# A change to a kernel

A Trainium2 kernel in raw Bass. Each change is traced through the code before it is run; then its result is given, and at the end why.

## The inputs

The reference program's inputs, by name, type and shape:

~~~text
x: float32 [3125, 256]
src: int32 [50000]
dst: int32 [50000]
edge_type_2: int32 [50000]
edge_weight: float32 [50000]
L0_gnn_W1: float32 [256, 256]
L0_gnn_W2: float32 [256, 256]
L1_gnn_W_rel: float32 [2, 256, 256]
L1_gnn_b_rel: float32 [2, 256]
L1_gnn_W_ih: float32 [1024, 256]
L1_gnn_b_ih: float32 [1024]
L1_gnn_b_hh: float32 [1024]
L1_gnn_W1: float32 [128, 256]
L1_gnn_b1: float32 [128]
L1_gnn_W2: float32 [128, 128]
L1_gnn_b2: float32 [128]
L1_gnn_W3: float32 [256, 128]
L1_gnn_b3: float32 [256]
~~~

## The kernel

This version passes the check below. Parts that the changes do not touch are left out, as marked.

~~~python
from contextlib import ExitStack
import numpy as np
import concourse.bass as bass
from concourse import mybir
F32 = mybir.dt.float32
I32 = mybir.dt.int32
ALU = mybir.AluOpType
ACT = mybir.ActivationFunctionType
AX_X = mybir.AxisListType.X
XY = mybir.AxisListType.XY
P = 128
N_NODES = 3125
N_EDGES = 50000
D = 256
K = D // P
CHUNKS = -(-N_NODES // P)
NODES = CHUNKS * P
LAST_ROWS = N_NODES - (CHUNKS - 1) * P
TILES = -(-N_EDGES // P)
BLOCK = 8
BLOCKS = -(-TILES // BLOCK)
COLS = BLOCKS * BLOCK
ROUND = 2 * BLOCK
ROUNDS = TILES // ROUND
TAIL = TILES - ROUNDS * ROUND
BUILD_AT = 2
SPAN = 32
# ... lines 28 to 34 stand in the diff
EPS = 1e-5
# ... lines 36 to 39 left out
GATHER_ROUNDS = 20
GATHERED = GATHER_ROUNDS * ROUND
BUILT = COLS - GATHERED
GROUP = 12
BUILD_GROUPS = BUILT // GROUP
GROUP_ROUNDS = 3
# ... lines 46 to 49 left out
APPLY_WIDTH = 2
# ... lines 51 to 58 stand in the diff
PAD_REL = REL
def build(nc, x, src_t, dst_t, dst_seq, rel_t, weight_t, w_prop1, w_prop2, w_rel_t, b_rel_cols, b_rel_row,
          w_ih_t, b_ih_cols, b_hh_cols, w_mlp1, b_mlp1, w_mlp2, b_mlp2, w_mlp3, b_mlp3, out):
    with ExitStack() as ctx:
        def sb(name, shape, dt=F32):
            return ctx.enter_context(nc.sbuf_tensor(name, shape, dt))
        def bank(name):
            return ctx.enter_context(nc.psum_tensor(name, [P, 512], F32))
        def sem(name):
            return ctx.enter_context(nc.semaphore(name))
# ... lines 69 to 74 stand in the diff
        part = sb("part", [P, CHUNKS, P])
# ... lines 76 to 104 left out
        zeros = sb("zeros", [P, K, P])
        ones = sb("ones", [P, P])
        identity = sb("identity", [P, P])
# ... lines 108 to 113 left out
        w_prop = [sb("w_prop1_sb", [P, K, D]), sb("w_prop2_sb", [P, K, D])]
# ... lines 115 to 125 left out
        w3 = sb("w3_sb", [HALF, D])
# ... lines 127 to 134 stand in the diff
        mean_var = sb("mean_var", [P, CHUNKS, 2])
        std = sb("std", [P, CHUNKS])
        rstd = sb("rstd", [P, CHUNKS])
# ... lines 138 to 145 stand in the diff
        cell = two_turned("cell", [P, K])
        cell_tanh = two_turned("cell_tanh", [P, K])
# ... lines 148 to 150 left out
        tile_ps = [bank(f"tile_ps{i}") for i in range(max(BANKS))]
        group_ps = tile_ps[BANKS[0]:BANKS[0] + 2]
        iota_ps = bank("iota_ps")
        ps_a, ps_b, ps_c = ([bank(f"ps_{n}"), tile_ps[i]] for i, n in enumerate("abc"))
# ... lines 155 to 170 left out
        table_stored = [sem(f"table_stored{p}") for p in range(PROPS)]
        staged = [sem(f"staged{h}") for h in range(2)]
        gathered = [sem(f"gathered{s}") for s in range(ROUND)]
        hot_ready, sel_ready, product_done, added = (
            sem("hot_ready"), sem("sel_ready"), sem("product_done"), sem("added"))
        wide_staged, wide_gathered, wide_sel, wide_product, wide_added = (
# ... lines 177 to 182 stand in the diff
            sem("operands_ready"), sem("built"), sem("accumulated"), sem("group_applied"), sem("group_added"),
            sem("group_cleared"))
        rows_ready = sem("rows_ready")
        x2_ready, bn_ready, stats_ready, std_ready, rstd_ready, shift_ready, hidden_ready = (
            sem("x2_ready"), sem("bn_ready"), sem("stats_ready"), sem("std_ready"), sem("rstd_ready"),
            sem("shift_ready"), sem("hidden_ready"))
# ... lines 189 to 200 left out
        def settle(eng):
            eng.sem_inc(settled, 1)
        def chunk_cols(c):
            return acc[:, :, bass.ds(c * P, P)]
        def chunk_nodes(c):
# ... lines 206 to 223 stand in the diff
            for g in range(GROUPS):
                sp.dma_start(nodes[:, g * GC * D:(g + 1) * GC * D].rearrange("p (c f) -> p c f", f=D),
                             x.rearrange("(c p) f -> p c f", p=P)[:, g * GC:(g + 1) * GC, :]).then_inc(x_in[g], 16)
                if g == 0:
                    sp.dma_start(dst_i[:, :], dst_t).then_inc(dst_in, 16)
            sp.dma_start(seq_i[:, :], dst_seq).then_inc(seq_in, 16)
            for to, of in ((src_idx, src_t), (weight, weight_t), (rel_i, rel_t)):
                sp.dma_start(to[:, :], of).then_inc(edges_in, 16)
            def stage(p, i, half):
                index = msg_idx if p == 2 else src_idx
                sp.dma_start(idx_stage[:, half * BLOCK:(half + 1) * BLOCK],
# ... lines 235 to 241 stand in the diff
            for g in range(GROUPS):
                a, b = g * GC, (g + 1) * GC
                sp.wait_ge(group_hidden, g + 1)
                if SHARES[g]:
                    sp.wait_ge(group_scaled, sum(SHARES[:g + 1]))
# ... lines 247 to 255 left out
            with sp.If(disordered == 0):
                for p in range(PROPS):
                    if p > 0:
                        for half in range(2):
                            indices_read(p, 0, half)
# ... lines 261 to 271 stand in the diff
                sp.wait_ge(staged[0], 16)
                sp.wait_ge(msg_ready, 1)
                for p in range(PROPS):
                    index = msg_idx if p == 2 else src_idx
                    with sp.Fori(0, TILES) as j:
                        sp.dma_start(idx_stage[:, 0:1], index[:, bass.ds(j, 1)]).then_inc(wide_staged, 16)
# ... lines 278 to 281 left out
        def _(pool):
# ... lines 283 to 312 left out
            def round_(p, i, first, tiles):
# ... lines 314 to 320 stand in the diff
                    gather(p, s, gathered[s])
            disordered = path(pool)
            with pool.If(disordered == 0):
# ... lines 324 to 332 stand in the diff
                    table_complete(p)
                    with pool.Fori(0, TILES) as j:
                        pool.wait_ge(wide_staged, (j + (TILES * p + 1)) * 16)
# ... lines 336 to 339 left out
        def _(dve):
# ... lines 341 to 459 left out
            def add_tile(p, i, s, start):
                dve.wait_ge(product_done, i * ROUND + (FIRST_TILE[p] + s + 1))
                if p > 0 or s > 0 or not isinstance(i, int) or i > 0:
                    dve.wait_ge(added, i * ROUND + (FIRST_TILE[p] + s))
                window = acc[:, :, bass.ds(start, SPAN)]
                own = (s % SIDE) * SPAN
# ... lines 466 to 475 stand in the diff
                dve.wait_ge(bn_ready, c + 1)
# ... lines 477 to 483 stand in the diff
                nc.vector.scalar_tensor_tensor(out=shift[0:n, v:v + 1], in0=mean_var[0:n, v, 0:1], scalar=-1.0,
                                               in1=rstd[0:n, v:v + 1], op0=ALU.mult, op1=ALU.mult)\
                    .then_inc(shift_ready, 1)
# ... lines 487 to 504 left out
            def chunk_step(p, c, s):
                if p == 1:
                    if s == 9:
                        residual(c)
                    if s == 10:
                        norm_scale(c)
                if p == 2:
                    if s == 13:
                        cell_state(c)
                    if s == 14:
                        lstm_out(c)
                    if s == 2:
                        result(c)
            def whole_chunk(p, c):
                for s in (*range(BLOCK, ROUND), *range(BLOCK)):
                    chunk_step(p, c, s)
# ... lines 521 to 530 stand in the diff
                    cell_state(b)
                    lstm_out(b)
                    result(a)
                    result(b)
# ... lines 535 to 541 left out
            def accumulate(u, n, place):
# ... lines 543 to 548 left out
                nc.vector.tensor_tensor(window, group_ps[n % 2][:, 0:CHUNKS * NARROW]
                                        .rearrange("p (c n) -> p c n", n=NARROW), window, ALU.add)\
                    .then_inc(accumulated, 1)
            def places(u, n):
                _, found = nc.values_load_multi_w_load_instructions(
# ... lines 554 to 568 stand in the diff
                if q == AHEAD - 1:
                    starts_of[:] = places(u, 0)
                    operands(u, q)
                if q in BUILD_STEPS and q > BUILD_STEPS[0]:
                    n = BUILD_STEPS.index(q)
                    if n - 1 == GROUP // 2:
                        starts_of[:] = places(u, GROUP // 2)
                    accumulate(u, n - 1, starts_of[(n - 1) % (GROUP // 2)])
                    if n + AHEAD - 1 < GROUP:
                        operands(u, n + AHEAD - 1)
# ... lines 579 to 585 stand in the diff
                        starts = first_destinations(2 * i + s // BLOCK)
                    add_tile(p, i, s, starts[s % BLOCK])
                    if s == BUILD_AT and tiles == ROUND:
                        build_block(p, 2 * i + 1, 1)
                    if s == BLOCK + BUILD_AT and not (p == 0 and isinstance(i, int) and i == GATHER_ROUNDS - 1):
                        build_block(p, 2 * i + 2, 0)
# ... lines 592 to 599 stand in the diff
            dve.wait_ge(iota_ready, 2)
            dve.wait_ge(const_made, 3)
            disordered = path(dve)
            with dve.If(disordered == 0):
# ... lines 604 to 613 left out
                for p in range(1, PROPS):
                    dve.wait_ge(acc_cleared, CHUNKS * p)
                    build_block(p, 0, 0)
                    round_(p, 0, None, None, ROUND)
# ... lines 618 to 626 stand in the diff
                gate_bias()
# ... lines 628 to 633 left out
                for p in range(PROPS):
# ... lines 635 to 637 left out
                    with dve.Fori(0, TILES) as j:
                        with dve.Fori(0, CHUNKS) as w:
# ... lines 640 to 644 left out
                            nc.vector.tensor_tensor(chunk_cols(w), pair(tile_ps[0]), chunk_cols(w), ALU.add)\
                                .then_inc(wide_added, 1)
# ... lines 647 to 655 stand in the diff
            nc.scalar.activation(first_root[:, :], eps[:, :], ACT.Sqrt).then_inc(settled, 1)
# ... lines 657 to 662 left out
            for g in range(GROUPS):
# ... lines 664 to 670 left out
                last.then_inc(group_hidden, 1)
            act.wait_ge(const_made, 3)
            def take_sums(p, c):
                nc.scalar.activation(sums[:], chunk_cols(c), ACT.Copy).then_inc(sums_ready[p], 1)
                if p < PROPS - 1:
# ... lines 676 to 689 stand in the diff
                if shared:
                    buffer_free(1, c)
                act.wait_ge(dense_done, c + 1)
                settle(act)
# ... lines 694 to 715 stand in the diff
                        q = r * K + m
                        done = nc.scalar.activation(rel1_t[v][:, r, m, 0:n], ps[:, m * P:m * P + n], ACT.Relu,
# ... lines 718 to 733 stand in the diff
                        (ps_a, gate_i, 0, ACT.Sigmoid), (ps_b, gate_g, 2, ACT.Tanh),
# ... lines 735 to 755 left out
            def store_result(c):
                v, n = work(c)
# ... lines 758 to 770 stand in the diff
                    message_rows(c)
                if p == 2:
                    gates(c)
                    tanh_cell(c)
                    mlp_first(c)
                    mlp_second(c)
# ... lines 777 to 794 stand in the diff
                    mlp_first(a)
                    tanh_cell(b)
                    mlp_second(a)
                    mlp_first(b)
# ... lines 799 to 804 stand in the diff
                nc.scalar.activation(hid[0:rows_n, c, :], late_bank(n)[0:rows_n, 0:D], ACT.Copy)\
                    .then_inc(rows_ready, 1)
                act.wait_ge(rows_ready, n + 1)
                act.dma_start(table[1][c * P:c * P + rows_n, :], hid[0:rows_n, c, :]).then_inc(table_stored[1], 16)
# ... lines 809 to 815 stand in the diff
                        c = u * GROUP_ROUNDS + q
# ... lines 817 to 826 stand in the diff
                    nc.scalar.activation(chunk_cols(c), zeros[:], ACT.Copy).then_inc(acc_cleared, 1)
                for p in range(1, PROPS):
                    if p == 2:
# ... lines 830 to 850 stand in the diff
            pe.wait_ge(edge_step, 1)
            nc.tensor.matmul(ps_a[0][:, 0:COLS], ones[0:1, :], dst_f[0:1, :], start=True, stop=True)\
# ... lines 853 to 857 left out
            def tile(p, i, s):
# ... lines 859 to 865 stand in the diff
                for k in range(K):
                    last = nc.tensor.matmul(tile_ps[s % BANKS[p]][:, k * P:(k + 1) * P], rows[:, s, k * P:(k + 1) * P],
# ... lines 868 to 901 stand in the diff
                for k in range(K):
                    last = nc.tensor.matmul(cols, rel1_t[v][:, r, k, 0:n], w_rel[:, r, k, :], start=False,
                                            stop=(k == K - 1))
                last.then_inc(rel2_done, 1)
            def gate_product(c, t):
                v, n = work(c)
                ps, gate = ((ps_a[v], 0), (ps_b[v], 2), (ps_c[v], 3))[t]
                if t == 0:
                    wait_for_sums(c, 2)
                for m in range(K):
# ... lines 912 to 918 stand in the diff
                pe.wait_ge(lstm_ready, c + 1)
                for k in range(K):
                    last = nc.tensor.matmul(ps_a[v][:, 0:n], w1[:, k, :], lstm_t[v][:, k, 0:n], start=(k == 0),
                                            stop=(k == K - 1))
                last.then_inc(mlp1_done, 1)
# ... lines 924 to 934 left out
            def chunk_step(p, c, s):
                if p < 2 and s == 8:
                    apply(c, p)
                if p == 1:
                    if s == 13:
                        turn(c)
                    if s == 15:
                        rel_first(c, 0)
                    if s == 0:
                        rel_first(c, 1)
                    if s == 1:
                        rel_second(c, 0)
                    if s == 2:
                        rel_second(c, 1)
                if p == 2:
                    if s == 8:
                        gate_product(c, 0)
                    if s == 10:
                        gate_product(c, 1)
                    if s == 12:
                        gate_product(c, 2)
                    if s == 15:
                        mlp_first(c)
                    if s == 0:
                        mlp_second(c)
                    if s == 1:
                        mlp_third(c)
            def whole_chunk(p, c):
                for s in (*range(BLOCK, ROUND), *range(BLOCK)):
                    chunk_step(p, c, s)
            def tail_step(p, s):
# ... lines 966 to 1005 stand in the diff
                    pe.wait_ge(group_added, u + 1)
                if n >= 2:
                    pe.wait_ge(accumulated, u * GROUP + (n - 1))
                nc.tensor.matmul(group_ps[n % 2][:, 0:CHUNKS * NARROW], weighted_lo[:, n % AHEAD, :],
                                 keyed[:, n % AHEAD, :, :], start=True, stop=True).then_inc(built, 1)
            def build_steps(u, q):
                if q in BUILD_STEPS:
                    build(u, BUILD_STEPS.index(q))
                if q == APPLY_STEP:
# ... lines 1015 to 1025 stand in the diff
                for k in range(K):
                    last = nc.tensor.matmul(late_bank(n)[0:rows_n, 0:D], acc[:, k, c * P:c * P + rows_n],
                                            w_prop[0][:, k, :], start=(k == 0), stop=(k == K - 1))
                last.then_inc(dense_done, 1)
            def first_round_(i, u, q):
                for s in range(ROUND):
                    tile(0, i, s)
# ... lines 1033 to 1044 stand in the diff
            with pe.If(disordered == 0):
# ... lines 1046 to 1048 left out
                pe.wait_ge(group_scaled, sum(SHARES))
# ... lines 1050 to 1053 left out
                for s in range(ROUND):
                    tile(0, GATHER_ROUNDS - 1, s)
                    if s in LATE_STEPS:
                        n = LATE_STEPS[s]
                        if n == len(BUILT_CHUNKS):
                            pe.wait_ge(added, (GATHER_ROUNDS - 1) * ROUND + MARGIN)
                        late_apply(SUM_CHUNKS + n, LATE_CHUNKS[n])
                pe.wait_ge(added, GATHERED)
                for n in range(len(LATE_STEPS), len(LATE_CHUNKS)):
                    late_apply(SUM_CHUNKS + n, LATE_CHUNKS[n])
# ... lines 1064 to 1073 stand in the diff
                    with pe.Fori(0, TILES) as j:
                        pe.wait_ge(wide_gathered, (j + (TILES * p + 1)) * 16)
                        settle(pe)
                        with pe.Fori(0, CHUNKS) as w:
                            pe.wait_ge(wide_sel, (j + TILES * p) * CHUNKS + w + 1)
                            for k in range(K):
                                last = nc.tensor.matmul(tile_ps[0][:, k * P:(k + 1) * P],
# ... lines 1081 to 1090 stand in the diff
    from concourse.bass_utils import run_bass_kernel_spmd
# ... lines 1092 to 1132 left out
~~~

## The check

Each version is built for the chip and then run in the instruction-level simulator with its race detector on. The run must end, and the outputs must be finite and agree with the reference within bounds. A version can fail by a data race, a semaphore race, a deadlock, NaN or inf, wrong values, a read of memory that it has not written, or a refusal by the build. The simulator fills memory that was never written with NaN and refuses most reads of bytes that still belong to an earlier tile.

## Change 1, to the kernel above

~~~diff
--- before.py
+++ after.py
@@ -28,7 +28,7 @@
 SIDE = P // SPAN
 MARGIN = BLOCK
 LAST_MARGIN = 4
-BANKS = (2, 4, 4)
+BANKS = (2, 2, 4)
 PROPS = 3
 REL = 2
 HALF = D // 2
@@ -51,8 +51,16 @@
 GROUP_ADD_STEP = 46
 SUM_CHUNKS = BUILD_GROUPS * GROUP_ROUNDS
 assert BUILD_GROUPS * GROUP == BUILT and BUILD_GROUPS * GROUP_ROUNDS == GATHER_ROUNDS - 2
-FIRST_TILE = (0, GATHERED, GATHERED + TILES)
-FIRST_BLOCK = (0, GATHERED // BLOCK, GATHERED // BLOCK + BLOCKS)
+KEPT = 2
+KEPT_FIRST = GATHERED + (BUILD_GROUPS - KEPT) * GROUP
+KEPT_ROUNDS = KEPT_FIRST // ROUND
+KEPT_STEPS = (8, 44)
+PIECES = 5
+TRIO = KEPT_ROUNDS - 1
+assert KEPT_ROUNDS * ROUND == KEPT_FIRST and TRIO == CHUNKS - 3
+FIRST_TILE = (0, GATHERED, GATHERED + KEPT_FIRST)
+FIRST_BLOCK = (0, GATHERED // BLOCK, GATHERED // BLOCK + KEPT_FIRST // BLOCK + 1)
+ROUNDS_OF = (GATHER_ROUNDS, KEPT_ROUNDS, ROUNDS)
 BUILT_CHUNKS = tuple(range(SUM_CHUNKS + 3, CHUNKS))
 LATE_CHUNKS = (*BUILT_CHUNKS, SUM_CHUNKS, SUM_CHUNKS + 1, SUM_CHUNKS + 2)
 LATE_STEPS = {**{n: n for n in range(len(BUILT_CHUNKS))}, MARGIN + 1: len(BUILT_CHUNKS)}
@@ -69,6 +77,7 @@
         table = [nc.dram_tensor("table_hidden", (NODES, D), F32, kind="Internal").ap(),
                  nc.dram_tensor("table_mid", (N_NODES, D), F32, kind="Internal").ap(),
                  nc.dram_tensor("table_messages", (REL * N_NODES, D), F32, kind="Internal").ap()]
+        kept_parts = nc.dram_tensor("kept_parts", (KEPT * P, CHUNKS * P), F32, kind="Internal").ap()
         nodes = sb("nodes", [P, CHUNKS * D])
         acc = sb("acc", [P, K, NODES + P])
         hid = sb("hid", [P, CHUNKS, D])
@@ -127,8 +136,8 @@
         b3 = sb("b3_sb", [1, D])
         def two(name, shape):
             return [sb(f"{name}{v}", shape) for v in range(2)]
-        def two_turned(name, shape):
-            return [sb(f"{name}{v}", [*shape, n]) for v, n in enumerate((P, LAST_ROWS))]
+        def two_turned(name, shape, second=LAST_ROWS):
+            return [sb(f"{name}{v}", [*shape, n]) for v, n in enumerate((P, second))]
         sums = sb("sums", [P, K, P])
         out_rows = two("out_rows", [P, REL, D])
         bn = sb("bn", [P, CHUNKS, 6])
@@ -138,8 +147,8 @@
         shift = sb("shift", [P, CHUNKS])
         centred = sb("centred", [P, D])
         hidden = two("hidden", [P, D])
-        hidden_t = two_turned("hidden_t", [P, K])
-        rel1_t = two_turned("rel1_t", [P, REL, K])
+        hidden_t = two_turned("hidden_t", [P, K], P)
+        rel1_t = two_turned("rel1_t", [P, REL, K], P)
         gate_i = two_turned("gate_i", [P, K])
         gate_g = two_turned("gate_g", [P, K])
         gate_o = two_turned("gate_o", [P, K])
@@ -177,6 +186,7 @@
             sem("wide_staged"), sem("wide_gathered"), sem("wide_sel"), sem("wide_product"), sem("wide_added"))
         sums_ready = [sem(f"sums_ready{p}") for p in range(PROPS)]
         acc_cleared, dense_done = sem("acc_cleared"), sem("dense_done")
+        part_kept, part_in, hid_in = sem("part_kept"), sem("part_in"), sem("hid_in")
         seq_ready, steps_ready = sem("seq_ready"), sem("steps_ready")
         split_step, split_ready = sem("split_step"), sem("split_ready")
         operands_ready, built, accumulated, group_applied, group_added, group_cleared = (
@@ -206,18 +216,23 @@
             return nodes[:, bass.ds(c * D, D)]
         def pair(ps):
             return ps[:, 0:K * P].rearrange("p (k n) -> p k n", k=K)
-        def rounds_of(p):
-            return GATHER_ROUNDS if p == 0 else ROUNDS
-        def uses_before(p, extra):
-            return (0, GATHER_ROUNDS, GATHER_ROUNDS + ROUNDS + (1 if extra else 0))[p]
+        def uses_before(p):
+            return sum(ROUNDS_OF[:p])
         def is_last(c):
             return isinstance(c, int) and c == CHUNKS - 1
-        def work(c):
-            return (1, LAST_ROWS) if is_last(c) else (0, P)
+        def direct(c, p):
+            return is_last(c) or (p == 1 and isinstance(c, int) and c >= TRIO)
+        def work(c, p=None):
+            n = LAST_ROWS if is_last(c) else P
+            if p == 1:
+                return (1 if isinstance(c, int) and c == TRIO + 1 else 0), n
+            return (1 if is_last(c) else 0), n
+        def applied_bank(c, p):
+            return tile_ps[3] if p == 1 and is_last(c) else ps_a[work(c, p)[0]]
         def late_bank(n):
             return (ps_a[0], ps_b[0], ps_c[0])[(n - (SUM_CHUNKS - 1)) % 3]
-        def sums_of(c, k):
-            return acc[:, k, (CHUNKS - 1) * P:N_NODES] if is_last(c) else sums[:, k, :]
+        def sums_of(c, k, p):
+            return acc[:, k, c * P:c * P + work(c, p)[1]] if direct(c, p) else sums[:, k, :]
         block = ctx.enter_context(nc.Block())
         @block.sync
         def _(sp):
@@ -235,7 +250,17 @@
                              index[:, bass.ds((2 * i + half) * BLOCK, BLOCK)]).then_inc(staged[half], 16)
             def indices_read(p, rounds, half):
                 for s in range(half * BLOCK, (half + 1) * BLOCK):
-                    sp.wait_ge(gathered[s], (rounds + uses_before(p, s < TAIL)) * 16)
+                    sp.wait_ge(gathered[s], (rounds + uses_before(p)) * 16)
+            def load_table():
+                step = SUM_CHUNKS // 3
+                for a in range(0, SUM_CHUNKS, step):
+                    sp.dma_start(hid[:, a:a + step, :], table[1][a * P:(a + step) * P, :]
+                                 .rearrange("(c p) f -> p c f", p=P)).then_inc(hid_in, 16)
+            def load_part(g):
+                step = CHUNKS // PIECES
+                for a in range(0, CHUNKS, step):
+                    sp.dma_start(part[:, a:a + step, :], kept_parts[g * P:(g + 1) * P, a * P:(a + step) * P]
+                                 .rearrange("p (c n) -> p c n", n=P)).then_inc(part_in, 16)
             sp.wait_ge(edges_in, 48)
             for half in range(2):
                 stage(0, 0, half)
@@ -261,11 +286,28 @@
                             if p == 2 and half == 0:
                                 sp.wait_ge(msg_ready, 1)
                             stage(p, 0, half)
-                    with sp.Fori(1, rounds_of(p)) as i:
+                    first = 1
+                    if p == 1:
+                        sp.wait_ge(table_stored[1], CHUNKS * 16)
+                        sp.wait_ge(group_cleared, BUILD_GROUPS + 1)
+                        load_table()
+                        load_part(0)
+                        first = 2 + GROUP_ROUNDS + 1
+                        with sp.Fori(1, first - 1) as i:
+                            for half in range(2):
+                                indices_read(p, i, half)
+                                stage(p, i, half)
+                        indices_read(p, first - 1, 0)
+                        stage(p, first - 1, 0)
+                        sp.wait_ge(group_applied, BUILD_GROUPS + 1)
+                        load_part(1)
+                        indices_read(p, first - 1, 1)
+                        stage(p, first - 1, 1)
+                    with sp.Fori(first, ROUNDS_OF[p]) as i:
                         for half in range(2):
                             indices_read(p, i, half)
                             stage(p, i, half)
-                    if p > 0:
+                    if p == 2:
                         indices_read(p, ROUNDS, 0)
                         stage(p, ROUNDS, 0)
             with sp.Else():
@@ -314,7 +356,7 @@
                 for s in range(tiles):
                     if s % BLOCK == 0:
                         half = s // BLOCK
-                        pool.wait_ge(staged[half], (i + (uses_before(p, half * BLOCK < TAIL) + 1)) * 16)
+                        pool.wait_ge(staged[half], (i + (uses_before(p) + 1)) * 16)
                     if s % 4 == 0 and not first:
                         pool.wait_ge(product_done, i * ROUND + (FIRST_TILE[p] - ROUND + min(s + 4, tiles)))
                         settle(pool)
@@ -324,9 +366,9 @@
                 for p in range(PROPS):
                     table_complete(p)
                     round_(p, 0, True, ROUND)
-                    with pool.Fori(1, rounds_of(p)) as i:
+                    with pool.Fori(1, ROUNDS_OF[p]) as i:
                         round_(p, i, False, ROUND)
-                    if p > 0:
+                    if p == 2:
                         round_(p, ROUNDS, False, TAIL)
             with pool.Else():
                 for p in range(PROPS):
@@ -466,10 +508,10 @@
                 nc.vector.tensor_tensor(window, pair(tile_ps[s % BANKS[p]])[:, :, own:own + SPAN], window, ALU.add)\
                     .then_inc(added, 1)
             def residual(c):
-                v, n = work(c)
+                v, n = work(c, 1)
                 x_rows = chunk_nodes(c)[0:n, :]
                 dve.wait_ge(dense_done, c + (CHUNKS + 1))
-                nc.vector.tensor_tensor(x_rows, ps_a[v][0:n, 0:D], x_rows, ALU.add).then_inc(x2_ready, 1)
+                nc.vector.tensor_tensor(x_rows, applied_bank(c, 1)[0:n, 0:D], x_rows, ALU.add).then_inc(x2_ready, 1)
                 dve.wait_ge(x2_ready, c + 1)
                 settle(dve)
                 nc.vector.bn_stats(bn[0:n, v, :], x_rows).then_inc(bn_ready, 1)
@@ -477,7 +519,7 @@
                 settle(dve)
                 nc.vector.bn_aggr(mean_var[0:n, v, :], bn[0:n, v, :]).then_inc(stats_ready, 1)
             def norm_scale(c):
-                v, n = work(c)
+                v, n = work(c, 1)
                 dve.wait_ge(std_ready, c + 1)
                 nc.vector.reciprocal(rstd[0:n, v:v + 1], std[0:n, v:v + 1]).then_inc(rstd_ready, 1)
                 dve.wait_ge(rstd_ready, c + 1)
@@ -521,10 +563,9 @@
             def last_chunks(p):
                 a, b = CHUNKS - 2, CHUNKS - 1
                 if p == 1:
-                    residual(a)
-                    residual(b)
-                    norm_scale(a)
-                    norm_scale(b)
+                    for c in range(TRIO, CHUNKS):
+                        residual(c)
+                        norm_scale(c)
                 if p == 2:
                     cell_state(a)
                     lstm_out(a)
@@ -554,15 +595,15 @@
                     place_i[0:1, bass.ds(u * GROUP + n, GROUP // 2)], engines=[dve.engine], min_val=0,
                     max_val=P - NARROW, skip_runtime_bounds_check_because="the choice of the path rests on it")
                 return found
-            def group_add(u):
+            def group_add(u, n, tiles):
                 _, first = nc.values_load_multi_w_load_instructions(
                     dst_i[0:1, bass.ds(u * GROUP + GATHERED, 1)], engines=[dve.engine], min_val=0,
                     max_val=N_NODES - 1, skip_runtime_bounds_check_because="destinations are nodes")
-                dve.wait_ge(group_applied, u + 1)
-                dve.wait_ge(added, (u * GROUP_ROUNDS + 1) * ROUND + (GROUP_ADD_STEP + 1))
+                dve.wait_ge(group_applied, n + 1)
+                dve.wait_ge(added, tiles)
                 window = acc[:, :, bass.ds(first[0], P)]
                 nc.vector.tensor_tensor(window, pair(group_ps[0]), window, ALU.add).then_inc(group_added, 1)
-                dve.wait_ge(group_added, u + 2)
+                dve.wait_ge(group_added, n + 2)
             def build_steps(u, q, starts_of):
                 if q < AHEAD - 1:
                     operands(u, q)
@@ -579,7 +620,7 @@
                 if q == APPLY_STEP - 1:
                     accumulate(u, GROUP - 1, starts_of[GROUP // 2 - 1])
                 if q == GROUP_ADD_STEP:
-                    group_add(u)
+                    group_add(u, u, (u * GROUP_ROUNDS + 1) * ROUND + (GROUP_ADD_STEP + 1))
             def round_(p, i, late, early, tiles, group=None, group_round=0, places_now=None):
                 for s in range(tiles):
                     if s % BLOCK == 0:
@@ -592,8 +633,12 @@
                     chunk = late if s < BLOCK else early
                     if chunk is not None:
                         chunk_step(p, chunk, s)
-                    if group is not None:
-                        build_steps(group, group_round * ROUND + s, places_now)
+                    q = group_round * ROUND + s
+                    if group is not None and p == 0:
+                        build_steps(group, q, places_now)
+                    if group is not None and p == 1 and q == GROUP_ADD_STEP:
+                        group_add(group + (BUILD_GROUPS - KEPT), group + BUILD_GROUPS,
+                                  (group * GROUP_ROUNDS + 2) * ROUND + (FIRST_TILE[1] + GROUP_ADD_STEP + 1))
             nc.vector.tensor_copy(iota_cols, window_i[:]).then_inc(iota_ready, 1)
             nc.vector.tensor_copy(row_f[:, :], row_i[:, :]).then_inc(iota_ready, 1)
             dve.wait_ge(edges_in, 48)
@@ -618,9 +663,17 @@
                     if p == 1:
                         gate_bias()
                     round_(p, 1, None, 0, ROUND)
-                    with dve.Fori(2, ROUNDS) as i:
+                    first = 2
+                    if p == 1:
+                        with dve.Fori(0, KEPT) as g:
+                            for q in range(GROUP_ROUNDS):
+                                i = g * GROUP_ROUNDS + (q + 2)
+                                round_(p, i, g * GROUP_ROUNDS + q, g * GROUP_ROUNDS + (q + 1), ROUND, g, q)
+                        first += KEPT * GROUP_ROUNDS
+                    with dve.Fori(first, ROUNDS_OF[p]) as i:
                         round_(p, i, i - 2, i - 1, ROUND)
-                    round_(p, ROUNDS, ROUNDS - 2, None, TAIL)
+                    if p == 2:
+                        round_(p, ROUNDS, ROUNDS - 2, None, TAIL)
                     last_chunks(p)
             with dve.Else():
                 message_arrays()
@@ -647,9 +700,11 @@
                             dve.wait_ge(wide_added, done)
                     if p > 0:
                         whole_chunk(p, 0)
-                        with dve.Fori(1, CHUNKS - 1) as c:
+                        rest = TRIO if p == 1 else CHUNKS - 1
+                        with dve.Fori(1, rest) as c:
                             whole_chunk(p, c)
-                        whole_chunk(p, CHUNKS - 1)
+                        for c in range(rest, CHUNKS):
+                            whole_chunk(p, c)
         @block.scalar
         def _(act):
             act.wait_ge(eps_made, 1)
@@ -676,14 +731,19 @@
                     act.wait_ge(sums_ready[p], c + 1)
                     settle(act)
                     nc.scalar.activation(chunk_cols(c), zeros[:], ACT.Copy).then_inc(acc_cleared, 1)
-            def clear_last(p):
+            def clear_direct(p, c):
                 if p < PROPS - 1:
-                    act.wait_ge(dense_done, CHUNKS * (p + 1))
-                    nc.scalar.activation(chunk_cols(CHUNKS - 1), zeros[:], ACT.Copy).then_inc(acc_cleared, 1)
+                    act.wait_ge(dense_done, CHUNKS * p + c + 1)
+                    nc.scalar.activation(chunk_cols(c), zeros[:], ACT.Copy).then_inc(acc_cleared, 1)
             def buffer_free(p, c):
-                if not is_last(c) and not (isinstance(c, int) and c == 0):
+                if not direct(c, p) and not (isinstance(c, int) and c == 0):
                     act.wait_ge(table_stored[p], c * 16)
                     settle(act)
+            def message_place(c):
+                if direct(c, 1):
+                    rows_flat = part[:].rearrange("p c n -> p (c n)")[:, (c - TRIO) * REL * D:(c - TRIO + 1) * REL * D]
+                    return rows_flat.rearrange("p (r f) -> p r f", r=REL)
+                return out_rows[0]
             def mid_rows(c, shared=True):
                 v, n = work(c)
                 y = out_rows[v][0:n, 0, :]
@@ -694,22 +754,24 @@
                 nc.scalar.activation(y, ps_a[v][0:n, 0:D], ACT.Copy).then_inc(rows_ready, 1)
                 act.wait_ge(rows_ready, c + 1)
                 act.dma_start(table[1][bass.ds(c * P, n), :], y).then_inc(table_stored[1], 16)
-            def norm(c):
-                v, n = work(c)
+            def deviation(c):
+                v, n = work(c, 1)
                 act.wait_ge(stats_ready, c + 1)
                 nc.scalar.activation(std[0:n, v:v + 1], mean_var[0:n, v, 1:2], ACT.Sqrt, bias=eps[0:n, 0:1])\
                     .then_inc(std_ready, 1)
+            def norm(c):
+                v, n = work(c, 1)
                 act.wait_ge(shift_ready, c + 1)
                 settle(act)
                 nc.scalar.activation(hidden[v][0:n, :], chunk_nodes(c)[0:n, :], ACT.Relu, bias=shift[0:n, v:v + 1],
                                      scale=rstd[0:n, v:v + 1]).then_inc(hidden_ready, 1)
             def copy_turned(c):
-                v, n = work(c)
+                v, n = work(c, 1)
                 act.wait_ge(turned, c + 1)
                 nc.scalar.activation(hidden_t[v][:, :, 0:n], pair(ps_b[v])[:, :, 0:n], ACT.Copy)\
                     .then_inc(turned_copied, 1)
             def rel_first(c):
-                v, n = work(c)
+                v, n = work(c, 1)
                 for r, ps in enumerate((ps_c[v], ps_b[v])):
                     act.wait_ge(rel1_done, REL * c + (r + 1))
                     for m in range(K):
@@ -718,16 +780,16 @@
                                                     bias=b_rel_c[:, q:q + 1])
                     done.then_inc(rel1_ready, 1)
             def message_rows(c):
-                v, n = work(c)
+                v, n = work(c, 1)
                 buffer_free(2, c)
                 for r, ps in enumerate((ps_a[v], ps_c[v])):
                     act.wait_ge(rel2_done, REL * c + (r + 1))
                     settle(act)
-                    nc.scalar.activation(out_rows[v][0:n, r, :], ps[0:n, 0:D], ACT.Relu)\
+                    nc.scalar.activation(message_place(c)[0:n, r, :], ps[0:n, 0:D], ACT.Relu)\
                         .then_inc(rows_ready, 1)
                 act.wait_ge(rows_ready, REL * c + (CHUNKS + REL))
                 act.dma_start(table[2].rearrange("(r n) f -> n r f", r=REL)[bass.ds(c * P, n), :, :],
-                              out_rows[v][0:n, :, :]).then_inc(table_stored[2], 16)
+                              message_place(c)[0:n, :, :]).then_inc(table_stored[2], 16)
             def gates(c):
                 v, n = work(c)
                 for t, (ps, to, gate, func) in enumerate((
@@ -758,13 +820,14 @@
                 act.wait_ge(y_ready, c + 1)
                 act.dma_start(out[bass.ds(c * P, n), :], out_rows[v][0:n, 0, :]).then_inc(y_stored, 16)
             def chunk(p, c):
-                if is_last(c):
-                    clear_last(p)
+                if direct(c, p):
+                    clear_direct(p, c)
                 else:
                     take_sums(p, c)
                 if p == 0:
                     mid_rows(c)
                 if p == 1:
+                    deviation(c)
                     norm(c)
                     copy_turned(c)
                     rel_first(c)
@@ -777,18 +840,8 @@
                     store_result(c)
             def last_chunks(p):
                 a, b = CHUNKS - 2, CHUNKS - 1
-                take_sums(p, a)
-                if p == 1:
-                    norm(a)
-                    copy_turned(a)
-                    norm(b)
-                    clear_last(p)
-                    rel_first(a)
-                    copy_turned(b)
-                    message_rows(a)
-                    rel_first(b)
-                    message_rows(b)
                 if p == 2:
+                    take_sums(p, a)
                     gates(a)
                     tanh_cell(a)
                     gates(b)
@@ -799,6 +852,25 @@
                     mlp_second(b)
                     store_result(a)
                     store_result(b)
+            def trio():
+                a, b, c = range(TRIO, CHUNKS)
+                deviation(a)
+                norm(a)
+                deviation(b)
+                copy_turned(a)
+                norm(b)
+                deviation(c)
+                norm(c)
+                for left in (a, b, c):
+                    clear_direct(1, left)
+                rel_first(a)
+                copy_turned(b)
+                message_rows(a)
+                rel_first(b)
+                copy_turned(c)
+                message_rows(b)
+                rel_first(c)
+                message_rows(c)
             def late_mid_rows(n, c):
                 rows_n = LAST_ROWS if is_last(c) else P
                 act.wait_ge(dense_done, n + 1)
@@ -809,7 +881,7 @@
             disordered = path(act)
             act.wait_ge(weights_in, 16 * WEIGHTS)
             with act.If(disordered == 0):
-                with act.Fori(0, BUILD_GROUPS) as u:
+                def beside_group(u, keep):
                     for q in range(GROUP_ROUNDS):
                         act.wait_ge(added, (u * GROUP_ROUNDS + q) * ROUND + (ROUND + MARGIN))
                         settle(act)
@@ -817,10 +889,24 @@
                         take_sums(0, c)
                         mid_rows(c, False)
                         act.wait_ge(table_stored[1], (c + 1) * 16)
+                        if keep and q == 1:
+                            act.wait_ge(accumulated, (u + 1) * GROUP)
+                            settle(act)
+                            step = CHUNKS // PIECES
+                            for a in range(0, CHUNKS, step):
+                                act.dma_start(kept_parts[bass.ds((u - (BUILD_GROUPS - KEPT)) * P, P),
+                                                         a * P:(a + step) * P].rearrange("p (c n) -> p c n", n=P),
+                                              part[:, a:a + step, :]).then_inc(part_kept, 16)
+                    if keep:
+                        act.wait_ge(part_kept, (u - (BUILD_GROUPS - KEPT - 1)) * (PIECES * 16))
                     act.wait_ge(group_added, u + 2)
                     settle(act)
                     nc.scalar.activation(part[:], zeros[:, 0:1, :].to_broadcast([P, CHUNKS, P]), ACT.Copy)\
                         .then_inc(group_cleared, 1)
+                with act.Fori(0, BUILD_GROUPS - KEPT) as u:
+                    beside_group(u, False)
+                with act.Fori(BUILD_GROUPS - KEPT, BUILD_GROUPS) as u:
+                    beside_group(u, True)
                 for n, c in enumerate(LATE_CHUNKS, SUM_CHUNKS):
                     late_mid_rows(n, c)
                 for c in LATE_CHUNKS:
@@ -830,21 +916,28 @@
                         act.wait_ge(bias_ready, 1)
                     act.wait_ge(added, FIRST_TILE[p] + ROUND + MARGIN)
                     chunk(p, 0)
-                    with act.Fori(1, ROUNDS - 1) as c:
+                    with act.Fori(1, ROUNDS_OF[p] - 1) as c:
                         act.wait_ge(added, c * ROUND + (FIRST_TILE[p] + ROUND + MARGIN))
                         settle(act)
                         chunk(p, c)
-                    act.wait_ge(added, FIRST_TILE[p] + ROUNDS * ROUND + LAST_MARGIN)
-                    last_chunks(p)
+                    if p == 1:
+                        act.wait_ge(group_applied, BUILD_GROUPS + KEPT)
+                        trio()
+                    else:
+                        act.wait_ge(added, FIRST_TILE[p] + ROUNDS * ROUND + LAST_MARGIN)
+                        last_chunks(p)
             with act.Else():
                 for p in range(PROPS):
                     if p == 2:
                         act.wait_ge(bias_ready, 1)
                     act.wait_ge(wide_added, TILES * CHUNKS * (p + 1))
                     chunk(p, 0)
-                    with act.Fori(1, CHUNKS - 1) as c:
+                    rest = TRIO if p == 1 else CHUNKS - 1
+                    with act.Fori(1, rest) as c:
                         chunk(p, c)
-                    chunk(p, CHUNKS - 1)
+                    act.wait_ge(group_cleared, 1)
+                    for c in range(rest, CHUNKS):
+                        chunk(p, c)
         @block.tensor
         def _(pe):
             pe.wait_ge(const_made, 1)
@@ -859,7 +952,7 @@
                 j = i * ROUND + (FIRST_TILE[p] + s)
                 if s % BLOCK == 0:
                     pe.wait_ge(sel_ready, 2 * i + (FIRST_BLOCK[p] + s // BLOCK + 1))
-                pe.wait_ge(gathered[s], (i + (uses_before(p, s < TAIL) + 1)) * 16)
+                pe.wait_ge(gathered[s], (i + (uses_before(p) + 1)) * 16)
                 if p > 0 or s >= BANKS[p] or not isinstance(i, int) or i > 0:
                     pe.wait_ge(added, j - (BANKS[p] - 1))
                 side = s - s % SIDE
@@ -868,34 +961,38 @@
                                             sel[:, side:side + SIDE, :], start=True, stop=True)
                 last.then_inc(product_done, 1)
             def wait_for_sums(c, p):
-                if not is_last(c):
+                if not direct(c, p):
                     pe.wait_ge(sums_ready[p], c + 1)
             def apply(c, p):
-                v, n = work(c)
+                n = work(c, p)[1]
+                if p == 1 and isinstance(c, int) and c == TRIO:
+                    pe.wait_ge(rows_ready, CHUNKS + REL * TRIO)
                 wait_for_sums(c, p)
                 for k in range(K):
-                    last = nc.tensor.matmul(ps_a[v][0:n, 0:D], sums_of(c, k), w_prop[p][:, k, :], start=(k == 0),
+                    last = nc.tensor.matmul(applied_bank(c, p)[0:n, 0:D], sums_of(c, k, p), w_prop[p][:, k, :], start=(k == 0),
                                             stop=(k == K - 1))
                 last.then_inc(dense_done, 1)
             def turn(c):
-                v, n = work(c)
+                v, n = work(c, 1)
                 pe.wait_ge(hidden_ready, c + 1)
                 for k in range(K):
                     last = nc.tensor.transpose(ps_b[v][:, k * P:k * P + n], hidden[v][0:n, k * P:(k + 1) * P],
                                                identity[0:n, 0:n])
                 last.then_inc(turned, 1)
             def rel_first(c, r):
-                v, n = work(c)
+                v, n = work(c, 1)
                 ps = (ps_c[v], ps_b[v])[r]
                 if r == 0:
                     pe.wait_ge(turned_copied, c + 1)
+                    if is_last(c):
+                        pe.wait_ge(rows_ready, CHUNKS + REL * (TRIO + 1))
                 for m in range(K):
                     for k in range(K):
                         last = nc.tensor.matmul(ps[:, m * P:m * P + n], w_rel[:, r, k, m * P:(m + 1) * P],
                                                 hidden_t[v][:, k, 0:n], start=(k == 0), stop=(k == K - 1))
                 last.then_inc(rel1_done, 1)
             def rel_second(c, r):
-                v, n = work(c)
+                v, n = work(c, 1)
                 cols = (ps_a[v], ps_c[v])[r][0:n, 0:D]
                 nc.tensor.matmul(cols, ones[0:1, 0:n], b_rel_r[0:1, r * D:(r + 1) * D], start=True, stop=False)
                 pe.wait_ge(rel1_ready, REL * c + (r + 1))
@@ -912,7 +1009,7 @@
                     col = gate * D + m * P
                     for k in range(K):
                         last = nc.tensor.matmul(ps[:, m * P:m * P + n], w_ih[:, k, col:col + P],
-                                                sums_of(c, k), start=(k == 0), stop=(k == K - 1))
+                                                sums_of(c, k, 2), start=(k == 0), stop=(k == K - 1))
                 last.then_inc(gate_done, 1)
             def mlp_first(c):
                 v, n = work(c)
@@ -966,40 +1063,63 @@
                 a = CHUNKS - 2
                 if p == 2 and s in (4, 5, 6):
                     gate_product(a, s - 4)
-            def keep_busy(n):
+            def keep_busy(n, ps):
                 for _ in range(n):
-                    nc.tensor.matmul(tile_ps[-1][:, 0:D], identity[:, :], zeros[:].rearrange("p k n -> p (k n)"),
+                    nc.tensor.matmul(ps[:, 0:D], identity[:, :], zeros[:].rearrange("p k n -> p (k n)"),
                                      start=True, stop=True)
             def last_chunks(p):
                 a, b = CHUNKS - 2, CHUNKS - 1
-                if p == 1:
-                    apply(a, p)
                 pe.wait_ge(added, FIRST_TILE[p] + TILES)
-                if p == 1:
-                    apply(b, p)
-                    keep_busy(6)
-                    turn(a)
-                    rel_first(a, 0)
-                    rel_first(a, 1)
-                    turn(b)
-                    rel_second(a, 0)
-                    rel_second(a, 1)
-                    rel_first(b, 0)
-                    rel_first(b, 1)
-                    rel_second(b, 0)
-                    rel_second(b, 1)
                 if p == 2:
                     gate_product(b, 0)
                     gate_product(b, 1)
                     gate_product(b, 2)
                     mlp_first(a)
                     mlp_second(a)
-                    keep_busy(1)
+                    keep_busy(1, tile_ps[3])
                     mlp_third(a)
-                    keep_busy(1)
+                    keep_busy(1, tile_ps[3])
                     mlp_first(b)
                     mlp_second(b)
                     mlp_third(b)
+            def trio():
+                a, b, c = range(TRIO, CHUNKS)
+                pe.wait_ge(added, FIRST_TILE[1] + KEPT_FIRST)
+                apply(a, 1)
+                apply(b, 1)
+                apply(c, 1)
+                keep_busy(4, tile_ps[2])
+                turn(a)
+                for r in range(REL):
+                    rel_first(a, r)
+                turn(b)
+                for r in range(REL):
+                    rel_second(a, r)
+                for r in range(REL):
+                    rel_first(b, r)
+                turn(c)
+                for r in range(REL):
+                    rel_second(b, r)
+                for r in range(REL):
+                    rel_first(c, r)
+                for r in range(REL):
+                    rel_second(c, r)
+            def part_product(m):
+                k, c = m // CHUNKS, m % CHUNKS
+                last = nc.tensor.matmul(group_ps[0][:, k * P:(k + 1) * P], hid[:, c, k * P:(k + 1) * P],
+                                        part[:, c, :], start=(c == 0), stop=(c == CHUNKS - 1))
+                if m == K * CHUNKS - 1:
+                    last.then_inc(group_applied, 1)
+            def kept_steps(g, q):
+                first, end = KEPT_STEPS
+                if q == first:
+                    pe.wait_ge(hid_in, 3 * 16)
+                    pe.wait_ge(part_in, (g + 1) * (PIECES * 16))
+                    pe.wait_ge(group_added, g + (BUILD_GROUPS + 1))
+                if first <= q < end:
+                    total, steps_n = K * CHUNKS, end - first
+                    for m in range((q - first) * total // steps_n, (q - first + 1) * total // steps_n):
+                        part_product(m)
             def build(u, n):
                 pe.wait_ge(operands_ready, (u * GROUP + n) * 2 + 2)
                 if n == 0:
@@ -1015,11 +1135,7 @@
                     pe.wait_ge(accumulated, (u + 1) * GROUP)
                 for m in range((q - APPLY_STEP) * APPLY_WIDTH, (q - APPLY_STEP + 1) * APPLY_WIDTH):
                     if 0 <= m < K * CHUNKS:
-                        k, c = m // CHUNKS, m % CHUNKS
-                        last = nc.tensor.matmul(group_ps[0][:, k * P:(k + 1) * P], hid[:, c, k * P:(k + 1) * P],
-                                                part[:, c, :], start=(c == 0), stop=(c == CHUNKS - 1))
-                        if m == K * CHUNKS - 1:
-                            last.then_inc(group_applied, 1)
+                        part_product(m)
             def late_apply(n, c):
                 rows_n = LAST_ROWS if is_last(c) else P
                 pe.wait_ge(rows_ready, n - 2)
@@ -1033,12 +1149,14 @@
                     if s == BLOCK:
                         apply(i - 1, 0)
                     build_steps(u, q * ROUND + s)
-            def round_(p, i, late, early, tiles):
+            def round_(p, i, late, early, tiles, group=None, group_round=0):
                 for s in range(tiles):
                     tile(p, i, s)
                     chunk = late if s < BLOCK else early
                     if chunk is not None:
                         chunk_step(p, chunk, s)
+                    if group is not None:
+                        kept_steps(group, group_round * ROUND + s)
                     if tiles == TAIL:
                         tail_step(p, s)
             disordered = path(pe)
@@ -1064,10 +1182,22 @@
                 for p in range(1, PROPS):
                     round_(p, 0, None, None, ROUND)
                     round_(p, 1, None, 0, ROUND)
-                    with pe.Fori(2, ROUNDS) as i:
+                    first = 2
+                    if p == 1:
+                        with pe.Fori(0, KEPT) as g:
+                            for q in range(GROUP_ROUNDS):
+                                i = g * GROUP_ROUNDS + (q + 2)
+                                round_(p, i, g * GROUP_ROUNDS + q, g * GROUP_ROUNDS + (q + 1), ROUND, g, q)
+                        first += KEPT * GROUP_ROUNDS
+                    with pe.Fori(first, ROUNDS_OF[p]) as i:
                         round_(p, i, i - 2, i - 1, ROUND)
-                    round_(p, ROUNDS, ROUNDS - 2, None, TAIL)
-                    last_chunks(p)
+                    if p == 1:
+                        for s in range(BLOCK):
+                            chunk_step(p, TRIO - 1, s)
+                        trio()
+                    else:
+                        round_(p, ROUNDS, ROUNDS - 2, None, TAIL)
+                        last_chunks(p)
             with pe.Else():
                 pe.wait_ge(weights_in, 16 * WEIGHTS)
                 for p in range(PROPS):
@@ -1081,10 +1211,12 @@
                                                         rows[:, 0, k * P:(k + 1) * P], sel_wide[:, :],
                                                         start=True, stop=True)
                             last.then_inc(wide_product, 1)
-                    with pe.Fori(0, CHUNKS - 1) as c:
+                    rest = TRIO if p == 1 else CHUNKS - 1
+                    with pe.Fori(0, rest) as c:
                         whole_chunk(p, c)
                     pe.wait_ge(wide_added, TILES * CHUNKS * (p + 1))
-                    whole_chunk(p, CHUNKS - 1)
+                    for c in range(rest, CHUNKS):
+                        whole_chunk(p, c)
 def kernel(x, src, dst, edge_type_2, edge_weight, L0_gnn_W1, L0_gnn_W2, L1_gnn_W_rel, L1_gnn_b_rel, L1_gnn_W_ih,
            L1_gnn_b_ih, L1_gnn_b_hh, L1_gnn_W1, L1_gnn_b1, L1_gnn_W2, L1_gnn_b2, L1_gnn_W3, L1_gnn_b3):
     import concourse.bacc as bacc
~~~

### Trace

1. Hunks in order.
   - Constants: `BANKS` becomes (2, 2, 4). The sizes are CHUNKS=25, TILES=391, ROUNDS=24, TAIL=7, GATHERED=320, KEPT_FIRST=368, KEPT_ROUNDS=23, TRIO=22. `FIRST_TILE`=(0,320,688), `FIRST_BLOCK`=(0,40,87), `ROUNDS_OF`=(20,23,24).
   - Buffers: DRAM `kept_parts` [256, 3200]; second copies of `hidden_t` and `rel1_t` widened to 128; semaphores `part_kept`, `part_in`, `hid_in`.
   - Helpers: `uses_before`, `direct`, `work(c,p)`, `applied_bank`, `sums_of`.
   - Sync: reloads `hid[0:18]` and `part`; p=1 staging is split at round 5. Pool: new counts.
   - Vector: `residual`, `norm_scale`, `group_add` and the p=1 loops. Scalar: part stores, `deviation`, `clear_direct`, `message_place`, `trio`.
   - Tensor: `apply`, `trio`, `part_product`, `kept_steps`. The Else branches peel chunks 22 to 24.

2. Tile and index counts. `product_done` and `added` total 320 after p=0 and 320+23*16=688 after p=1, which equals `FIRST_TILE[2]`. Each half is staged 20, 23, then 24 times (25 for half 0), so `uses_before` is 0, 20, 43. Pool waits (i+43+1)*16 in p=2, and `tile` uses the same base. p=1 has no tail, so the removed `s < TAIL` correction has nothing to correct. These counts agree.

3. Selection blocks. p=1 uses blocks 0..45, but `s == BLOCK + BUILD_AT` in round 22 also builds block 46. Does that unused block break p=2? It adds one `sel_ready`: 40+47=87, and `FIRST_BLOCK[2]` is 40+46+1=87. Block 46 goes to half 0, whose tiles 352..359 were already added when DVE reaches s=10. Columns 368..375 lie inside 392. The body of `build_block` is left out; the printed counts close.

4. Saving parts. For u=4, q=1, ACT waits `accumulated` >= 60. The group starts one round after u*3, and its last accumulate is at APPLY_STEP-1. Fifty products at two a step must end before step 46, so that is at most about step 20, while ACT's `added` wait there is at step 24. There is no cycle. Five DMAs add 80 to `part_kept`; ACT waits 80 at u=4 and 160 at u=5 before it clears `part`. The full count is required, as the Trainium skill's DMA page demands. The DRAM rows are (u-4)*128, so 0 and 128, in bounds.

5. Reloading. SP waits `table_stored[1]` >= 400, then `group_cleared` >= 7 (the initial one plus six groups). Hence the `kept_parts` writes have landed, `part` is zeroed and idle, and PE has finished the p=0 group products on `hid`. `load_table` writes `hid` chunks 0..17 in three DMAs. Who supplies 18..24? `late_mid_rows` writes `hid[0:rows_n, c, :]` for exactly LATE_CHUNKS = 21..24, 18, 19, 20, and its stores are in the 400. Rows 53..127 of chunk 24 keep the older values that p=0 products already used; sources below 3125 give them zero weight.

6. Second reload. Does SP deadlock on `group_applied` >= 7? Group 0 occupies rounds 2, 3, 4, and its last product is at step 43, round 4, s=11. SP has staged rounds 1..4 and half 0 of round 5 before the wait, so PE reaches it. Half 1 of round 5 is staged after `load_part(1)`. Group 1 waits for `part_in` 160 at round 5, s=8; SP issues that load without needing anything later from PE. The second load starts after the matmul that finishes reading `part`. In-order matmul completion makes that one increment sufficient.

7. Part products. Steps 8..43 partition 50 products exactly. Bank `group_ps[0]` is `tile_ps[2]`; p=1 tiles now use banks 0 and 1 only. k=0 finishes before k=1 begins with `start=True`, so the PSUM page's bank-wide clearing of bits loses no partial sum. PE waits `group_added` 7 then 8; DVE waits `group_applied` 7 then 8 and makes `group_added` 8 then 9. At g=0, step 46 is round 4 s=14: `added` is 320+64+15=399, and the wait is 2*16+320+47=399. For g=1 both sides gain 48.

8. Completeness of sums. ACT's p=1 loop takes c=1..21; c=21 waits 320+360, within the 368 gathered tiles. Chunks 22..24 are read directly after `added` >= 688, and both group adds precede those adds on DVE. Could a kept window touch an already taken chunk? Tile 368 comes after the 360 tiles that finish chunk 21 on the ordered path, so its destinations are in chunk 22 or later. The `path` code is left out.

9. `trio` banks. Chunks 22 and 24 use v=0 and chunk 23 uses v=1. `apply(22)` reuses `ps_a[0]` after `rows_ready` 69=25+44, so chunk 21's second message read is over. `apply(23)` uses `tile_ps[0]` and `apply(24)` uses `tile_ps[3]`, both idle. `keep_busy` writes `tile_ps[2]` after DVE's last group read. `turn(c)` overwrites `ps_b[0]` after `rel_second(a,1)` waited for `rel1_ready` 46. `rel_first(c,0)` waits `rows_ready` 71=25+46, freeing `ps_a[0]` and `ps_c[0]`. No bank is met by two engines here.

10. `trio` SBUF. DVE rewrites `mean_var` v=0 after `std_ready` 24. It rewrites `shift` v=0 after `std_ready` 25, made by `deviation(c)` behind `norm(a)` on ACT's FIFO. `hidden[0]` is rewritten after `turned` 23, `hidden_t[0]` after `rel1_done` 46, and `rel1_t[0]` after `rel2_done` 46. Chunk 23 needs 128 columns in v=1, which the widening gives.

11. `trio` progress. ACT reaches `rel_first(a)` after norms a, b, c, which need only the three applies, `turn(a)` and DVE. PE issues `turn(b)` before `rel_second(a)`, matching `copy_turned(b)` before `message_rows(a)`. `turn(c)` precedes `rel_second(b)`, matching `copy_turned(c)`. `buffer_free(2,c)` still waits 352 and 368 for chunks 22 and 23, since `direct(c,2)` is false; those are stores already issued, so it only delays.

12. Message storage in `part`: the three slices end at column 1536 of 3200. ACT first waits `group_applied` >= 8, so PE is done with `part`. The Else branch waits `group_cleared` >= 1 for the initial clear.

13. Clears and entry to p=2. Chunks 0..21 plus three `clear_direct` give 25, so `acc_cleared` reaches 50. PE's first p=2 tile needs gathers behind all message stores, so ACT has finished with `tile_ps[0..2]`. PE runs chunk 21's late steps explicitly. In Else, chunk 22's 69 and chunk 24's 71 are reached by the preceding chunks.

14. Resources. The widening adds 600+1200 bytes per partition, and three semaphores are added. The total cannot be formed from the printed lines. The new DMAs touch only DRAM and SBUF, and matmul outputs remain within one bank.

15. Weighing. No fault is established. The riskiest new access is the reload of `part` beside PE's products, closed by `sp.wait_ge(group_applied, BUILD_GROUPS + 1)` and `pe.wait_ge(part_in, (g + 1) * (PIECES * 16))`. What remains is the unseen `build_block` and the unsummed SBUF space. The forecast is a pass.

Verdict before the run: it passes the check (chance of passing: 84 in 100).

### Result

The version passed the check.

## Why change 1 passed

A near version failed with a data race:

~~~text
PsumBankConflict: PSUM bank conflict (core 0): Activation READ(ps_a) and the earlier PE WRITE(ps_a) both use PSUM bank 5, partitions 0-31, and nothing orders them: the earlier instruction is PE instruction #2298 and engine Activation is only synchronized with PE instructions through #2293.
Prior Instruction I-7101 :  PE Matmult out=[dt.float32@ps_a_set:[[512, 128], [1, 256]]] in=[dt.float32@w_prop2_sb_set+256:[[512, 128], [1, 256]], dt.float32@acc_set+6144:[[6656, 128], [1, 128]]] start_tensor_calc=False stop_tensor_calc=True tile_size=(128, 128) tile_position=(0, 0)  update:S[dense_done]++1
[cut]
~~~

From that version to this one:

~~~diff
--- before.py
+++ after.py
@@ -966,4 +966,6 @@
             def apply(c, p):
                 n = work(c, p)[1]
+                if p == 1 and isinstance(c, int) and c == TRIO:
+                    pe.wait_ge(rows_ready, CHUNKS + REL * TRIO)
                 wait_for_sums(c, p)
                 for k in range(K):
~~~

The easiest place to break is `apply(22)`, which writes `ps_a[0]`, the bank chunk 21's `message_rows` reads. For ordinary chunks, `wait_for_sums` protects it: ACT's `take_sums` for chunk c follows the bank reads of chunk c-1. The old `last_chunks` also called `take_sums(p, a)`. The change makes chunk 22 `direct`, so that wait is skipped. `pe.wait_ge(added, FIRST_TILE[1] + KEPT_FIRST)` orders PE behind DVE's adds, but not behind chunk 21's `message_rows`.

The new `pe.wait_ge(rows_ready, CHUNKS + REL * TRIO)` restores the order. `rows_ready` is 25 after p=0 and gains 2 per chunk, so 25 + 44 = 69 arrives only after both of chunk 21's reads.

The near version lacks exactly this wait. Its message names a PE write of `ps_a` taking `w_prop2_sb_set+256` and `acc_set+6144`. A row of `acc` is 2 * 3328 elements, and 6144 - 3328 = 2816 = 22 * 128, so this is chunk 22's k=1 product. The message names no ACT instruction, but the code leaves only `message_rows(21)`: in p=1 ACT reads `ps_a[0]` nowhere but in `message_rows`, and `message_rows(22)` waits on a `rel2_done` that PE raises after `apply(22)`.

The deciding rule is in the message and the PSUM page of the Trainium skill: two engines on one bank and quadrant need an order. The skill calls a collision a hardware error; no run on a chip is shown.

The trace in hindsight. The forecast was right. Step 9 decided it: "`apply(22)` reuses `ps_a[0]` after `rows_ready` 69=25+44", the very wait whose absence failed the near version. Step 15 ranks the reload of `part` as riskiest instead, though that reload is closed as quoted.

Step 8 rests on the left-out `path` code and step 3 on the left-out body of `build_block`; step 5's zero weight for the unused rows rests on unprinted weighting, and step 14 left the space total open. The simulator pass settles these for the inputs and path that ran, and the build settles the space. It shows nothing about a chip.

To carry over. When a change makes an item skip a staging copy, list everything the wait on that copy ordered besides the data. Here it also kept the next product off a PSUM bank that ScalarE was still reading.
